# A change to a kernel

A Trainium2 kernel in raw Bass. Each change is traced through the code before it is run; then its result is given, and at the end why.

## The inputs

From the reference program:

~~~python
kernel_name = 'mk_adj_resnorm_d4_adj_r2_62e921'
~~~

The reference program's inputs, by name, type and shape:

~~~text
x: float32 [64, 128, 128]
adj: float32 [64, 128, 128]
L0_gnn_Wq: float32 [128, 128]
L0_gnn_Wk: float32 [128, 128]
L0_gnn_Wv: float32 [128, 128]
L1_gnn_W_l: float32 [128, 128]
L1_gnn_W_r: float32 [128, 128]
L1_gnn_w_attn: float32 [16]
L2_gnn_W1: float32 [256, 128]
L2_gnn_b1: float32 [128]
L2_gnn_W2: float32 [128, 128]
L2_gnn_b2: float32 [128]
L2_gnn_gamma: float32 [128]
L2_gnn_beta: float32 [128]
L3_gnn_weight: float32 [128, 128]
L3_gnn_bias: float32 [128]
~~~

## The kernel

This version passes the check below. Parts that the changes do not touch are left out, as marked.

~~~python
from contextlib import ExitStack
import concourse.bass as bass
from concourse import mybir
F32 = mybir.dt.float32
ALU = mybir.AluOpType
ACT = mybir.ActivationFunctionType
AX = mybir.AxisListType
P = 128
B = 64
HEADS = 8
HF = P // HEADS
SLOPE = 0.2
# ... lines 13 to 19 left out
TILES = 10
ECAP = TILES * P
CHUNK = 512
CHUNKS = -(-ECAP // CHUNK)
Q = 4
# ... lines 25 to 31 left out
class Steps:
    def __init__(self, eng, sem, base=0):
        self.eng, self.sem, self.base, self.n = eng, sem, base, 0
    def add(self, instruction):
        instruction.then_inc(self.sem, 1)
        self.n += 1
    def wait(self):
        self.eng.wait_ge(self.sem, self.base + self.n)
def layer0(nc, e):
    c = ExitStack()
    with c:
        def sb(name, shape, dt=F32):
            return c.enter_context(nc.sbuf_tensor("a_" + name, shape, dt))
        def sem(name):
            return c.enter_context(nc.semaphore("a_" + name))
        cur, ident = e.cur, e.ident
        xin = sb("xin", [P, 2, G, P])
# ... lines 49 to 56 left out
        top = sb("top", [P, 2, G])
# ... lines 58 to 62 left out
        res = sb("res", [P, G, P])
# ... lines 64 to 66 left out
        xT_mm, xT_ok, t_mm, t_ok, xv_mm, xv_ok, s_mm = (sem(k) for k in (
            "xT_mm", "xT_ok", "t_mm", "t_ok", "xv_mm", "xv_ok", "s_mm"))
        top_ok, ex_ok, pr_ok, prT_mm, prT_ok, o_mm, cen_ok, sq_ok = (sem(k) for k in (
            "top_ok", "ex_ok", "pr_ok", "prT_mm", "prT_ok", "o_mm", "cen_ok", "sq_ok"))
        res_ok, seq_f, seq_b = sem("res_ok"), sem("seq_f"), sem("seq_b")
# ... lines 72 to 84 left out
        with nc.Block() as block:
# ... lines 86 to 97 left out
            def _(pe):
                def front(n, b):
# ... lines 100 to 104 left out
                    m.then_inc(xT_mm, 1)
# ... lines 106 to 119 left out
                def back(n, b):
# ... lines 121 to 128 left out
                    if not (isinstance(n, int) and n == 0):
                        pe.wait_ge(res_ok, n)
                    for g in range(G):
                        m = pe.matmul(bO[:, P * g:P * g + P], prT[:, b, g, :], xv[:, b, g, :], start=True, stop=True)
                    m.then_inc(o_mm, 1)
                pipeline(pe, front, back)
            @block.scalar
            def _(act):
                def front(n, b):
                    act.wait_ge(xT_mm, n + 1)
                    if not isinstance(n, int) or n >= 2:
                        act.wait_ge(s_mm, n - 1)
                    act.copy(xT[:, b, :, :], grp(bX)).then_inc(xT_ok, 1)
                    act.wait_ge(xv_mm, n + 1)
                    if not isinstance(n, int) or n >= 2:
                        act.wait_ge(o_mm, n - 1)
                    act.copy(xv[:, b, :, :], grp(bV)).then_inc(xv_ok, 1)
# ... lines 146 to 151 left out
                def back(n, b):
                    act.wait_ge(prT_mm, n + 1)
                    act.copy(prT[:, b, :, :], grp(bP)).then_inc(prT_ok, 1)
                    act.wait_ge(cen_ok, n + 1)
                    for g in range(G):
# ... lines 157 to 160 left out
                        act.activation(junk[:, :], cur[:, n * G + g, :], ACT.Square,
                                       accum_out=e.sqsum[:, bass.ds(n * G + g, 1)]).then_inc(sq_ok, 1)
                pipeline(act, front, back)
            @block.vector
            def _(v):
                def front(n, b):
# ... lines 167 to 179 left out
                    v.tensor_reduce(top[:, b, :], sm[:, b, :, :], AX.X, ALU.max, negate=True).then_inc(top_ok, 1)
# ... lines 181 to 186 left out
                def back(n, b):
# ... lines 188 to 197 left out
                    v.wait_ge(o_mm, n + 1)
                    v.tensor_tensor(res[:, :, :], grp(bO), xin[:, b, :, :], ALU.add).then_inc(res_ok, 1)
                    v.wait_ge(res_ok, n + 1)
# ... lines 201 to 204 left out
                    v.tensor_tensor(cur[:, bass.ds(n * G, G), :], res[:, :, :],
                                    mean[:, :].unsqueeze(2).broadcast_to([P, G, P]), ALU.subtract).then_inc(cen_ok, 1)
# ... lines 207 to 211 left out
        def sem(name):
            return c.enter_context(nc.semaphore("p_" + name))
# ... lines 214 to 247 left out
def packed_buffers(nc, c, tag, slots):
# ... lines 249 to 251 left out
    def sem(name):
        return c.enter_context(nc.semaphore(tag + name))
# ... lines 254 to 257 left out
    s.after = sb("after", [P, ECAP])
    s.SI = sb("SI", [P, 2, ECAP], F32R)
    s.SJ = sb("SJ", [P, slots, ECAP], F32R)
    s.SIT = sb("SIT", [P, slots, TILES, P])
    s.xin = sb("xin", [P, 2, P])
    s.xT = sb("xT", [P, P])
    s.hi = sb("hi", [P, 2, 2 * P], F32R)
    s.lo = sb("lo", [P, 2, 2 * P], F32R)
    s.junk = sb("junk", [P, P])
# ... lines 267 to 273 stand in the diff
    s.si_ok = sem("si_ok")
    s.c_mm = sem("c_mm")
    s.sj_ok = sem("sj_ok")
    s.s_mm = sem("s_mm")
    s.sit_ok = sem("sit_ok")
    s.xT_mm = sem("xT_mm")
# ... lines 280 to 291 left out
def tiles(k):
    return range(4 * k, min(4 * k + 4, TILES))
def every_step(eng, step, extra):
    for pos in range(8):
        step(0, pos, False)
    with eng.Fori(1, B // 8 - 1) as K:
        for pos in range(8):
            step(K, pos, True)
    for n in range(B - 8, B + extra):
        step(n // 8, n % 8, False)
def load_adjacency(sp, e, s):
    for n in range(2):
        sp.dma_start(s.ain[:, n, :], e.adj_v[:, n, :]).then_inc(s.a_in[n], 16)
    with sp.Fori(1, B // 2) as k:
# ... lines 306 to 319 stand in the diff
    first, end = e.first[:, bass.ds(n, 1)], e.end[:, bass.ds(n, 1)]
    v.wait_ge(s.a_in[b], 16 * (4 * K + pos // 2) + 16)
    q.add(v.tensor_tensor_scan(s.number[:, :], e.ones[:, :], s.ain[:, b, :], first, ALU.mult, ALU.add))
    if late:
        v.wait_ge(s.c_mm, 3 * n - 3)
    q.wait()
    v.tensor_tensor(s.C[:, b, :], s.number[:, :], s.ain[:, b, :], ALU.mult).then_inc(s.c_ok, 1)
    q.add(v.tensor_scalar(s.after[:, :], e.number1[:, :], first, None, ALU.is_gt))
    if late:
        for sem in si_users:
            v.wait_ge(sem, 3 * n - 3)
    q.wait()
    v.scalar_tensor_tensor(s.SI[:, b, :], e.number1[:, :], end, s.after[:, :], ALU.is_le, ALU.mult).then_inc(s.si_ok, 1)
def split_low(v, s, ring, K, pos, late, hi_count):
    n = 8 * K + pos
    v.wait_ge(s.hi_ok, hi_count * n + hi_count)
    if late:
# ... lines 337 to 347 left out
def transpose_rows(pe, e, s, bank, pos, k):
    for j in tiles(k):
        m = pe.transpose(bank[:, P * (j - 4 * k):P * (j - 4 * k) + P], s.SI[:, pos % 2, P * j:P * j + P].bitcast(F32),
                         e.ident[:, :])
    m.then_inc(s.s_mm, 1)
def evacuate_rows(act, s, ring, K, pos):
    n = 8 * K + pos
    for k in range(CHUNKS):
        act.wait_ge(s.s_mm, 3 * n + k + 1)
        act.copy(s.SIT[:, pos % s.slots, tiles(k).start:tiles(k).stop, :],
                 ring[k][:, 0:width(k)].rearrange("p (j i) -> p j i", i=P)).then_inc(s.sit_ok, 1)
def gather_pairs(pe, s, bank, pos, k):
    w, cs, b = width(k), chunk(k), pos % 2
    pe.matmul(bank[:, 0:w], s.hi[:, b, 0:P], s.SJ[:, pos % s.slots, cs], start=True, stop=False)
# ... lines 362 to 367 stand in the diff
    z.add(v.tensor_scalar(s.mean[:, :], s.mean[:, :], 1.0 / P, None, ALU.mult))
    z.wait()
    v.tensor_tensor(e.cur[:, bass.ds(Q * i, Q), :], s.res[:, :, :], s.mean[:, :].unsqueeze(2).broadcast_to([P, Q, P]),
                    ALU.subtract).then_inc(s.cen_ok, 1)
def squares(act, e, s, i):
    act.wait_ge(s.cen_ok, i + 1)
    for q in range(Q):
        act.wait_ge(s.sq_ok, Q * i + q + 1)
        act.activation(s.junk[:, :], e.cur[:, Q * i + q, :], ACT.Square,
                       accum_out=e.sqsum[:, bass.ds(Q * i + q, 1)]).then_inc(s.sq_ok, 1)
def layer1_packed(nc, e):
    c = ExitStack()
    with c:
        def sb(name, shape, dt=F32):
            return c.enter_context(nc.sbuf_tensor("b_" + name, shape, dt))
        def sem(name):
            return c.enter_context(nc.semaphore("b_" + name))
        LAG = 5
        W = P + HEADS
        H = Q * HEADS
# ... lines 388 to 394 left out
        top = sb("top", [H, ECAP])
        aT = sb("aT", [P, 2, TILES, H])
        wt = sb("wt", [P, 2, TILES, W])
# ... lines 398 to 408 left out
        at_ok = sem("at_ok")
        g_mm = sem("g_mm")
        w_ok = sem("w_ok")
        wa_ok = sem("wa_ok")
        o_mm = sem("o_mm")
        os_ok = sem("os_ok")
        seq_c = sem("seq_c")
        ring = e.banks[0:3]
        bU = e.banks[3:5]
# ... lines 418 to 420 left out
        def prepared(n, inner):
            return inner or n + 1 < B
        def summed(n, inner):
            return inner or LAG <= n < B + LAG
        def softened(n, pos, inner):
            return pos % Q == 0 and (inner or Q <= n <= B)
        def finished(n, pos, inner):
            return pos % Q == 1 and (inner or n >= Q + LAG)
        def batches(K, pos):
            return 8 // Q * K + pos // Q
        def softmaxes(K, pos):
            return 8 // Q * K + (pos - LAG) // Q + 1
        def parity(pos):
            return ((pos - LAG) // Q) % 2
        with nc.Block() as block:
            @block.sync
            def _(sp):
                load_adjacency(sp, e, s)
            @block.gpsimd
            def _(pool):
# ... lines 441 to 458 stand in the diff
                pe.transpose(ring[0][:, 0:P], s.xin[:, 0, :], e.ident[:, :]).then_inc(s.xT_mm, 1)
                pe.wait_ge(s.xT_ok, 1)
                pe.matmul(ring[1][:, 0:2 * P], s.xT[:, :], e.WlrT[:, :, :], start=True, stop=True).then_inc(s.p_mm, 1)
                def step(K, pos, inner):
                    n = 8 * K + pos
                    m, ms = n - LAG, (pos - LAG) % 8
                    A, N, S = scored(n, inner), prepared(n, inner), summed(n, inner)
                    if A:
# ... lines 467 to 469 left out
                        if inner or n > LAG:
# ... lines 471 to 474 left out
                        if inner or n > LAG:
# ... lines 476 to 482 left out
                    if N:
                        pe.wait_ge(s.x_ok, n + 2)
                        pe.wait_ge(s.sit_ok, 3 * n + 1)
                        pe.transpose(ring[0][:, 0:P], s.xin[:, (pos + 1) % 2, :], e.ident[:, :]).then_inc(s.xT_mm, 1)
# ... lines 487 to 516 left out
                    if A:
                        if pos % Q == 1 and (inner or n > Q):
                            pe.wait_ge(at_ok, batches(K, pos))
                        gather(0)
                        gather(1)
                    if S:
                        pe.wait_ge(w_ok, 3 * m + 3)
                        pe.wait_ge(wa_ok, m + 1)
                        for j in range(TILES):
                            d = pe.matmul(ring[2][:, 0:W], s.SIT[:, ms, j, :], wt[:, (pos - LAG) % 2, j, :],
                                          start=(j == 0), stop=(j == TILES - 1))
                        d.then_inc(o_mm, 1)
# ... lines 529 to 535 left out
                    if softened(n, pos, inner):
                        i = batches(K, pos)
                        pe.wait_ge(ex_ok, i)
                        if A:
# ... lines 540 to 547 stand in the diff
            def _(act):
                def project(K, pos, late, reuse):
                    n = 8 * K + pos
                    act.wait_ge(s.xT_mm, n + 1)
                    act.copy(s.xT[:, :], ring[0][:, 0:P]).then_inc(s.xT_ok, 1)
                    act.wait_ge(s.p_mm, n + 1)
                    if late:
                        act.wait_ge(s.u_mm, 3 * n - 3)
                    act.copy(s.hi[:, pos % 2, :], ring[1][:, 0:2 * P]).then_inc(s.hi_ok, 1)
# ... lines 557 to 562 stand in the diff
                    m = n - LAG
                    i = batches(K, pos)
                    if softened(n, pos, inner):
                        act.wait_ge(e_mm, 3 * n)
# ... lines 567 to 578 stand in the diff
                            if inner or 3 * n + k >= 2:
                                act.wait_ge(v_ok, 3 * n + k - 1)
                            b = (pos + k) % 2
                            act.mul(t[:, b, 0:width(k)], bU[b][:, 0:width(k)], SLOPE).then_inc(t_ok, 1)
                    if summed(n, inner):
                        act.wait_ge(o_mm, m + 1)
                        if (pos - LAG) % Q == 0 and (inner or m >= Q):
                            act.wait_ge(s.cen_ok, i - 1)
                        act.copy(os[:, (pos - LAG) % Q, :], ring[2][:, 0:W]).then_inc(os_ok, 1)
                    if softened(n, pos, inner):
                        act.wait_ge(z_ok, i)
                        act.activation(top[:, :], top[:, :], ACT.Exp).then_inc(ex_ok, 1)
                        for h in range(2):
                            act.wait_ge(at_mm, 2 * i - 1 + h)
                            d = act.copy(aT[:, (pos // Q + 1) % 2, TILES // 2 * h:TILES // 2 * (h + 1), :],
                                         bU[(pos + CHUNKS + h) % 2][:, 0:TILES // 2 * H].rearrange("p (j c) -> p j c", c=H))
                        d.then_inc(at_ok, 1)
                    if finished(n, pos, inner):
                        squares(act, e, s, i - 2)
                every_step(act, step, LAG + 2)
            @block.vector
            def _(v):
                prepare_edges(v, e, s, 0, 0, False, ())
                split_low(v, s, ring, 0, 0, False, 2)
                def step(K, pos, inner):
# ... lines 604 to 610 left out
                    if prepared(n, inner):
                        prepare_edges(v, e, s, K, pos + 1, inner or n + 1 >= 2, (s.s_mm, e_mm))
                    if summed(n, inner):
                        v.wait_ge(at_ok, softmaxes(K, pos))
                        if inner or m >= 2:
                            v.wait_ge(o_mm, m - 1)
                        for k in range(CHUNKS):
                            r = len(tiles(k))
                            v.wait_ge(g_mm, 3 * m + k + 1)
                            att = aT[:, parity(pos), 4 * k:4 * k + r, HEADS * q:HEADS * (q + 1)]
                            v.tensor_tensor(wt[:, b, 4 * k:4 * k + r, 0:P].rearrange("p r (h f) -> p r h f", h=HEADS),
# ... lines 622 to 628 stand in the diff
                        z.add(v.tensor_tensor(s.res[:, :, :].rearrange("p q (h f) -> p q h f", h=HEADS),
                                              os[:, :, 0:P].rearrange("p q (h f) -> p q h f", h=HEADS),
                                              rden[:, :, :].unsqueeze(3).broadcast_to([P, Q, HEADS, HF]), ALU.mult))
# ... lines 632 to 639 stand in the diff
                    if scored(n, inner):
                        for k in range(CHUNKS):
                            v.wait_ge(t_ok, 3 * n + k + 1)
# ... lines 643 to 645 left out
                            v.tensor_tensor(vv[:, b, 0:w], bU[b][:, 0:w], t[:, b, 0:w], ALU.max).then_inc(v_ok, 1)
                    if softened(n, pos, inner):
                        z = Steps(v, seq_z, 3 * (i - 1))
                        v.wait_ge(es_ok, i)
                        v.wait_ge(pad_ok, 2)
                        z.add(v.tensor_tensor(mark[:, 1:ECAP], es[H:2 * H, 1:ECAP], es[H:2 * H, 0:ECAP - 1], ALU.subtract))
                        z.wait()
                        z.add(v.tensor_tensor_scan(run[:, :], mark[:, 0:ECAP], es[0:H, :], LOWEST, ALU.add, ALU.max))
# ... lines 654 to 659 left out
                        v.tensor_tensor(top[:, :], es[0:H, :], top[:, :], ALU.subtract).then_inc(z_ok, 1)
                every_step(v, step, LAG + 2)
def layer2_packed(nc, e):
    c = ExitStack()
    with c:
        def sb(name, shape, dt=F32):
            return c.enter_context(nc.sbuf_tensor("c_" + name, shape, dt))
        def sem(name):
            return c.enter_context(nc.semaphore("c_" + name))
# ... lines 669 to 672 left out
        z = sb("z", [P, 2, TILES, P])
# ... lines 674 to 678 left out
        root_ok = sem("root_ok")
        inv_ok = sem("inv_ok")
        z_ok = sem("z_ok")
# ... lines 682 to 688 stand in the diff
        bO = e.banks[7]
        def gathered(n, inner):
            return inner or n < B
        def prepared(n, inner):
            return inner or n + 1 < B
        def summed(n, inner):
            return inner or 1 <= n <= B
# ... lines 696 to 699 left out
        with nc.Block() as block:
            @block.sync
            def _(sp):
                load_adjacency(sp, e, s)
# ... lines 704 to 715 stand in the diff
                pe.transpose(ring[0][:, 0:P], s.xin[:, 0, :], e.ident[:, :]).then_inc(s.xT_mm, 1)
                pe.wait_ge(s.xT_ok, 1)
                pe.matmul(ring[1][:, 0:2 * P], s.xT[:, :], e.W1s[:, :, :], start=True, stop=True).then_inc(s.p_mm, 1)
                def step(K, pos, inner):
                    n = 8 * K + pos
                    A, N, S = gathered(n, inner), prepared(n, inner), summed(n, inner)
# ... lines 722 to 734 left out
                    if N:
                        pe.wait_ge(s.x_ok, n + 2)
                        pe.wait_ge(s.sit_ok, 3 * n + 1)
                        pe.transpose(ring[0][:, 0:P], s.xin[:, (pos + 1) % 2, :], e.ident[:, :]).then_inc(s.xT_mm, 1)
# ... lines 739 to 755 left out
                    if S:
# ... lines 757 to 764 left out
                        d.then_inc(o_mm, 1)
# ... lines 766 to 774 left out
                every_step(pe, step, 2)
            @block.scalar
            def _(act):
                def project(K, pos, late):
                    n = 8 * K + pos
                    act.wait_ge(s.xT_mm, n + 1)
                    act.copy(s.xT[:, :], ring[0][:, 0:P]).then_inc(s.xT_ok, 1)
                    act.wait_ge(s.p_mm, n + 1)
# ... lines 783 to 788 stand in the diff
                    def rectify(k):
                        b = (pos + k) % 2
                        act.wait_ge(s.u_mm, 3 * n + k + 1)
                        if inner or 3 * n + k >= 2:
                            act.wait_ge(y_mm, 3 * n + k - 1)
                        act.activation(h[:, b, 0:width(k)], bU[b][:, 0:width(k)], ACT.Relu,
                                       bias=e.b1c[:, 0:1]).then_inc(h_ok, 1)
                    def square(k):
                        b = (pos + k) % 2
                        act.wait_ge(y_mm, 3 * n + k + 1)
                        if inner or 3 * n + k >= 2:
                            act.wait_ge(sum_ok, 3 * n + k - 1)
                        act.activation(ysq[:, b, 0:width(k)], bY[b][:, 0:width(k)], ACT.Square).then_inc(ysq_ok, 1)
                    def root(k):
                        r = len(tiles(k))
# ... lines 804 to 809 stand in the diff
                        evacuate_rows(act, s, ring, K, pos)
                        rectify(0)
                        rectify(1)
                    if prepared(n, inner):
                        project(K, pos + 1, inner or n + 1 >= 2)
                    if gathered(n, inner):
                        square(0)
                        rectify(2)
                        square(1)
                        root(0)
                        square(2)
                        root(1)
                        root(2)
                    if finished(n, pos, inner):
                        squares(act, e, s, batches(K, pos) - 1)
                every_step(act, step, 2)
            @block.vector
            def _(v):
                prepare_edges(v, e, s, 0, 0, False, ())
                split_low(v, s, ring, 0, 0, False, 1)
                def step(K, pos, inner):
# ... lines 831 to 838 left out
                    def scale(k):
# ... lines 840 to 843 left out
                        v.tensor_tensor(z[:, pos % 2, 4 * k:4 * k + r, :], bY[b][:, 0:width(k)].rearrange("p (j f) -> p j f", f=P),
                                        var[:, b, 0:r].unsqueeze(2).broadcast_to([P, r, P]), ALU.mult).then_inc(z_ok, 1)
                    if gathered(n, inner):
                        if inner or n >= 2:
                            v.wait_ge(s.u_mm, 3 * n - 3)
                        number_edges(v, e, s, ring, K, pos)
                    if prepared(n, inner):
# ... lines 851 to 857 stand in the diff
                        q.add(v.tensor_tensor(bb[:, :, :], e.bet[:, :].unsqueeze(1).broadcast_to([P, Q, P]),
                                              e.deg[:, 0, bass.ds(Q * i, Q)].unsqueeze(2).broadcast_to([P, Q, P]), ALU.mult))
                        q.wait()
# ... lines 861 to 868 stand in the diff
                    if gathered(n, inner):
                        if inner or n >= 2:
                            v.wait_ge(o_mm, n - 1)
                        total(0)
                        total(1)
                        scale(0)
                        total(2)
                        scale(1)
                        scale(2)
                every_step(v, step, 2)
class Masks:
    pass
def dense_masks(nc, c, e):
# ... lines 882 to 893 left out
    with nc.Block() as block:
        @block.gpsimd
        def _(pool):
# ... lines 897 to 900 left out
            pool.affine_select(out=m.Rep[:, :, :], in_=m.Rep[:, :, :], compare_op=ALU.not_equal, fill=1.0,
                               base=0, pattern=[[-1, P], [0, HEADS]], channel_multiplier=1).then_inc(masks, 1)
            pool.affine_select(out=m.RepT[:, :, :], in_=m.RepT[:, :, :], compare_op=ALU.is_ge, fill=0.0,
                               base=0, pattern=[[P, NRT], [-HEADS, P]], channel_multiplier=1).then_inc(masks, 1)
            pool.wait_ge(masks, 5)
            pool.affine_select(out=m.RepT[:, :, :], in_=m.RepT[:, :, :], compare_op=ALU.is_ge, fill=0.0,
                               base=HEADS - 1, pattern=[[-P, NRT], [HEADS, P]], channel_multiplier=-1).then_inc(masks, 1)
        @block.tensor
        def _(pe):
            pe.transpose(banks[1][0:HEADS, 0:P], e.hsel[:, :], e.ident[:, :]).then_inc(heads_mm, 1)
# ... lines 911 to 913 left out
        def _(v):
            v.wait_ge(masks, 3)
            v.tensor_scalar(m.Wpad[:, P - HEADS:P], e.hsel[:, :], e.wcol[:, 0:1], None, ALU.mult)
            v.tensor_copy(rep8[:, :].rearrange("k (r h) -> k r h", h=HEADS),
                          e.ident[0:HEADS, 0:HEADS].unsqueeze(1).broadcast_to([HEADS, RT, HEADS])).then_inc(made, 1)
            v.wait_ge(heads_mm, 1)
            v.tensor_copy(hselT[:, :], banks[1][0:HEADS, 0:P]).then_inc(made, 1)
# ... lines 921 to 924 left out
def layer1_dense(nc, e):
    c = ExitStack()
    with c:
        def sb(name, shape, dt=F32):
            return c.enter_context(nc.sbuf_tensor("gb_" + name, shape, dt))
        def sem(name):
            return c.enter_context(nc.semaphore("gb_" + name))
        cur, ident = e.cur, e.ident
        ain = sb("ain", [P, P])
        xin = sb("xin", [P, P])
# ... lines 935 to 942 left out
        top = sb("top", [P, 1])
        ex = sb("ex", [P, P])
        den = sb("den", [P, 1])
        aT = sb("aT", [P, P])
        od = sb("od", [P, P])
        res = sb("res", [P, P])
        mean = sb("mean", [P, 1])
        junk = sb("junk", [P, P])
        (a_in, x_ok, xT_mm, xT_ok, g_mm, gT_ok, lk_ok, lk_used, e_mm, rep_mm, arep_ok, top_ok, ex_ok, a_ok, aT_mm, aT_ok,
         o_mm, od_ok, out_mm, cen_ok, sq_ok, seq_g, seq_s, seq_t) = (sem(k) for k in (
# ... lines 953 to 958 left out
        with nc.Block() as block:
# ... lines 960 to 966 left out
            def _(pe):
                with pe.Fori(0, B) as n:
                    pe.wait_ge(x_ok, n + 1)
                    pe.transpose(bX[:, 0:P], xin[:, :], ident[:, :]).then_inc(xT_mm, 1)
# ... lines 971 to 976 left out
                    for t in range(NRT):
# ... lines 978 to 989 left out
                        pe.transpose(bT[:, 0:P], ex[:, :], ident[:, :]).then_inc(aT_mm, 1)
                        pe.wait_ge(aT_ok, m + 1)
                        pe.matmul(bO[:, 0:P], aT[:, :], gr[:, :], start=True, stop=True).then_inc(o_mm, 1)
# ... lines 993 to 995 left out
            def _(act):
                with act.Fori(0, B) as n:
                    act.wait_ge(xT_mm, n + 1)
                    act.copy(xT[:, :], bX[:, 0:P]).then_inc(xT_ok, 1)
                    act.wait_ge(g_mm, n + 1)
                    act.copy(gT[:, :, :], bG[:, 0:2 * P].rearrange("p (a f) -> p a f", a=2)).then_inc(gT_ok, 1)
                    act.copy(gr[:, :], bG[:, 2 * P:3 * P]).then_inc(seq_g, 1)
                    act.wait_ge(seq_g, n + 1)
                    for t in range(NRT):
                        m = NRT * n + t
                        act.wait_ge(top_ok, m + 1)
                        act.activation(ex[:, :], sc[:, :], ACT.Exp, bias=top[:, 0:1], accum_out=den[:, 0:1]).then_inc(ex_ok, 1)
                        act.wait_ge(aT_mm, m + 1)
                        act.copy(aT[:, :], bT[:, 0:P]).then_inc(aT_ok, 1)
                    act.wait_ge(cen_ok, n + 1)
                    act.activation(junk[:, :], cur[:, n, :], ACT.Square, accum_out=e.sqsum[:, bass.ds(n, 1)]).then_inc(sq_ok, 1)
                    act.wait_ge(sq_ok, n + 1)
            @block.vector
            def _(v):
                with v.Fori(0, B) as n:
                    v.tensor_copy(xin[:, :], cur[:, n, :]).then_inc(x_ok, 1)
                    v.wait_ge(gT_ok, n + 1)
                    v.wait_ge(seq_g, n + 1)
                    for t in range(NRT):
                        m = NRT * n + t
                        for k in range(RT // RS):
# ... lines 1022 to 1033 left out
                            v.scalar_tensor_tensor(lk[:, b, :, :], u[:, b, :, :], SLOPE, u[:, b, :, :],
                                                   ALU.mult, ALU.max).then_inc(lk_ok, 1)
# ... lines 1036 to 1066 left out
def layer2_dense(nc, e):
    c = ExitStack()
    with c:
        def sb(name, shape, dt=F32):
            return c.enter_context(nc.sbuf_tensor("gc_" + name, shape, dt))
        def sem(name):
            return c.enter_context(nc.semaphore("gc_" + name))
        cur, ident = e.cur, e.ident
        ain = sb("ain", [P, P])
        aT = sb("aT", [P, P])
        xin = sb("xin", [P, P])
# ... lines 1078 to 1086 left out
        res = sb("res", [P, P])
# ... lines 1088 to 1196 left out
def layer3(nc, e):
    c = ExitStack()
    with c:
        def sb(name, shape, dt=F32):
            return c.enter_context(nc.sbuf_tensor("d_" + name, shape, dt))
        def sem(name):
            return c.enter_context(nc.semaphore("d_" + name))
        cur, ident = e.cur, e.ident
# ... lines 1205 to 1208 left out
        aT = sb("aT", [P, 2, G, P])
        gT = sb("gT", [P, 2, G, P])
        res = sb("res", [P, G, P])
# ... lines 1212 to 1214 left out
        self_ok, sum_ok, root_ok, xd_ok, aT_mm, aT_ok, g_mm, g_ok, o_mm, res_ok, cen_ok, sq_ok, seq_f, seq_b = (
# ... lines 1216 to 1230 left out
        with nc.Block() as block:
            @block.sync
            def _(sp):
                def load(n, b):
                    sp.dma_start(ain[:, b, :, :], e.adj_v[:, bass.ds(n * G, G), :]).then_inc(a_in[b], 16)
# ... lines 1236 to 1243 left out
            def _(pe):
# ... lines 1245 to 1258 left out
                def back(n, b):
                    pe.wait_ge(g_ok, n + 1)
                    if not (isinstance(n, int) and n == 0):
                        pe.wait_ge(res_ok, n)
                    for g in range(G):
                        m = pe.matmul(bO[:, P * g:P * g + P], gT[:, b, g, :], e.W3[:, :], start=True, stop=True)
                    m.then_inc(o_mm, 1)
                pipeline(pe, front, back)
            @block.scalar
            def _(act):
                def front(n, b):
# ... lines 1270 to 1274 left out
                    act.copy(aT[:, b, :, :], grp(bA)).then_inc(aT_ok, 1)
                    act.wait_ge(g_mm, n + 1)
                    if not isinstance(n, int) or n >= 2:
                        act.wait_ge(o_mm, n - 1)
                    act.copy(gT[:, b, :, :], grp(bG)).then_inc(g_ok, 1)
                def back(n, b):
                    act.wait_ge(cen_ok, n + 1)
                    for g in range(G):
                        if not (isinstance(n, int) and n == 0 and g == 0):
                            act.wait_ge(sq_ok, G * n + g)
                        act.activation(junk[:, :], cur[:, n * G + g, :], ACT.Square,
                                       accum_out=e.sqsum[:, bass.ds(n * G + g, 1)]).then_inc(sq_ok, 1)
                pipeline(act, front, back)
            @block.vector
            def _(v):
                def front(n, b):
                    q = Steps(v, seq_f, 5 * n)
                    v.wait_ge(a_in[b], 8 * (n - b) + 16)
                    v.tensor_tensor(ain[:, b, :, :], ain[:, b, :, :],
                                    ident[:, :].unsqueeze(1).broadcast_to([P, G, P]), ALU.add).then_inc(self_ok, 1)
# ... lines 1295 to 1308 left out
                    v.tensor_tensor(xd[:, b, :, :], cur[:, bass.ds(n * G, G), :],
                                    dg[:, b, :].unsqueeze(2).broadcast_to([P, G, P]), ALU.mult).then_inc(xd_ok, 1)
                def back(n, b):
                    q = Steps(v, seq_b, 4 * n)
                    v.wait_ge(o_mm, n + 1)
# ... lines 1314 to 1316 left out
                    v.tensor_tensor(res[:, :, :], res[:, :, :], cur[:, bass.ds(n * G, G), :], ALU.add).then_inc(res_ok, 1)
                    v.wait_ge(res_ok, n + 1)
# ... lines 1319 to 1325 left out
                    v.tensor_tensor(cur[:, bass.ds(n * G, G), :], res[:, :, :],
                                    mean[:, :].unsqueeze(2).broadcast_to([P, G, P]), ALU.subtract).then_inc(cen_ok, 1)
                    v.wait_ge(cen_ok, n + 1)
                pipeline(v, front, back)
def roots(nc, e, tag):
    c = ExitStack()
    with c:
        root_ok, rstd_ok = (c.enter_context(nc.semaphore(tag + k)) for k in ("root_ok", "rstd_ok"))
        with nc.Block() as block:
            @block.scalar
            def _(act):
                act.activation(e.rstd[:, :], e.sqsum[:, :], ACT.Sqrt, bias=e.eps[:, 0:1],
                               scale=1.0 / P).then_inc(root_ok, 1)
            @block.vector
            def _(v):
                v.wait_ge(root_ok, 1)
                v.reciprocal(e.rstd[:, :], e.rstd[:, :]).then_inc(rstd_ok, 1)
# ... lines 1343 to 1352 left out
def normalise(nc, e, tag, last=False):
    c = ExitStack()
    with c:
        root_ok, rstd_ok, scaled, stored = (c.enter_context(nc.semaphore(tag + k)) for k in (
            "root_ok", "rstd_ok", "scaled", "stored"))
        with nc.Block() as block:
            @block.scalar
            def _(act):
                act.activation(e.rstd[:, :], e.sqsum[:, :], ACT.Sqrt, bias=e.eps[:, 0:1],
                               scale=1.0 / P).then_inc(root_ok, 1)
            @block.vector
            def _(v):
                v.wait_ge(root_ok, 1)
                v.reciprocal(e.rstd[:, :], e.rstd[:, :]).then_inc(rstd_ok, 1)
                v.wait_ge(rstd_ok, 1)
                with v.Fori(0, NG) as n:
                    part = e.cur[:, bass.ds(n * G, G), :]
                    v.tensor_tensor(part, part, e.rstd[:, bass.ds(n * G, G)].unsqueeze(2).broadcast_to([P, G, P]),
                                    ALU.mult).then_inc(scaled, 1)
            @block.tensor
            def _(pe):
                pe.wait_ge(rstd_ok, 1)
            @block.gpsimd
            def _(pool):
                pool.wait_ge(rstd_ok, 1)
            @block.sync
            def _(sp):
                sp.wait_ge(rstd_ok, 1)
                if last:
                    with sp.Fori(0, NG) as n:
                        sp.wait_ge(scaled, n + 1)
# ... lines 1384 to 1390 stand in the diff
            return ctx.enter_context(nc.sbuf_tensor(name, shape, dt))
        def pb(name, shape, dt=F32):
            return ctx.enter_context(nc.psum_tensor(name, shape, dt))
        def sem(name):
            return ctx.enter_context(nc.semaphore(name))
# ... lines 1396 to 1398 left out
        cur = sb("cur", [P, B, P])
        sqsum = sb("sqsum", [P, B])
        rstd = sb("rstd", [P, B])
        eps = sb("eps", [P, 1])
        ident = sb("ident", [P, P])
# ... lines 1404 to 1425 left out
        general = sb("general", [P, 1], I32)
# ... lines 1427 to 1429 left out
        with ExitStack() as c0:
# ... lines 1431 to 1443 left out
            with nc.Block() as block:
                @block.sync
                def _(sp):
# ... lines 1447 to 1451 left out
                    sp.dma_start(W3[:, :], weight).then_inc(weights_in, 16)
# ... lines 1453 to 1460 left out
                def _(pool):
# ... lines 1462 to 1474 left out
                    pool.affine_select(out=hsel[:, :], in_=hsel[:, :], compare_op=ALU.is_ge, fill=0.0,
                                       base=0, pattern=[[-HF, HEADS]], channel_multiplier=1).then_inc(masks, 1)
                    pool.wait_ge(masks, 11)
                    pool.affine_select(out=hsel[:, :], in_=hsel[:, :], compare_op=ALU.is_ge, fill=0.0,
                                       base=HF - 1, pattern=[[HF, HEADS]], channel_multiplier=-1).then_inc(masks, 1)
                @block.tensor
                def _(pe):
# ... lines 1482 to 1486 left out
                    pe.transpose(banks[0][:, 3 * P:4 * P], raw[:, 4, :], ident[:, :]).then_inc(w_ready, 1)
                @block.vector
                def _(v):
# ... lines 1490 to 1503 left out
                    H = Q * HEADS
# ... lines 1505 to 1534 left out
        e.cur = cur
        e.sqsum = sqsum
        e.rstd = rstd
        e.eps = eps
        e.ident = ident
# ... lines 1540 to 1561 left out
        e.general = general
        e.wide = wide
        e.banks = banks
        e.x_v = x_v
        e.adj_v = adj_v
# ... lines 1567 to 1603 stand in the diff
_OUTS = [((B, P, P), 'float32')]
def kernel(**inputs):
    import numpy as _np
# ... lines 1607 to 1622 left out
~~~

## The check

Each version is built for the chip and then run in the instruction-level simulator with its race detector on. The run must end, and the outputs must be finite and agree with the reference within bounds. A version can fail by a data race, a semaphore race, a deadlock, NaN or inf, wrong values, a read of memory that it has not written, or a refusal by the build. The simulator fills memory that was never written with NaN and refuses most reads of bytes that still belong to an earlier tile. The race detector takes semaphore waits and drains, with what follows from them, as order. Queue order serves between TensorE's matmuls and transposes, except in the row-tile case below; on another engine it does not order a compute instruction's write after an earlier compute instruction's read, whatever the distance. It also counts as data races, when nothing orders them, two engines on one PSUM bank and 32-partition quadrant, reads included; two matmuls from different row tiles of one tiling mode into one bank and quadrant; and two Pool instructions in which different Q7 cores both read or both write the same 16 partitions, the cores being counted from each operand's start partition. A wait on an engine's compute instruction covers its earlier compute instructions. Most reads of SBUF or PSUM bytes last written under another tensor's name are refused, padding included.

## Change 1, to the kernel above

~~~diff
--- before.py
+++ after.py
@@ -267,7 +267,6 @@
     s.mean = sb("mean", [P, Q])
     s.res = sb("res", [P, Q, P])
     s.a_in = [sem(f"a_in{b}") for b in range(2)]
-    s.x_seq = sem("x_seq")
     s.x_ok = sem("x_ok")
     s.seq_p = sem("seq_p")
     s.c_ok = sem("c_ok")
@@ -306,14 +305,12 @@
         for b in range(2):
             sp.wait_ge(s.c_ok, 2 * k + b - 1)
             sp.dma_start(s.ain[:, b, :], e.adj_v[:, 2 * k + b, :]).then_inc(s.a_in[b], 16)
-def normalise_x(pool, e, s, K, pos, late):
+def normalise_x(act, e, s, K, pos, late):
     n = 8 * K + pos
-    part = e.cur[:, bass.ds(n, 1), :].rearrange("p a f -> p (a f)")
-    pool.tensor_tensor(part, part, e.rstd[:, bass.ds(n, 1)].broadcast_to([P, P]), ALU.mult).then_inc(s.x_seq, 1)
-    pool.wait_ge(s.x_seq, n + 1)
     if late:
-        pool.wait_ge(s.xT_mm, n - 1)
-    pool.tensor_copy(s.xin[:, pos % 2, :], part).then_inc(s.x_ok, 1)
+        act.wait_ge(s.xT_mm, n - 1)
+    act.activation(s.xin[:, pos % 2, :], e.cur[:, bass.ds(n, 1), :].rearrange("p a f -> p (a f)"), ACT.Copy,
+                   scale=e.rstd[:, bass.ds(n, 1)]).then_inc(s.x_ok, 1)
 def prepare_edges(v, e, s, K, pos, late, si_users):
     n, b = 8 * K + pos, pos % 2
     q = Steps(v, s.seq_p, 2 * n)
@@ -362,6 +359,12 @@
     pe.matmul(bank[:, 0:w], s.lo[:, b, 0:P], s.SJ[:, pos % s.slots, cs], start=False, stop=False)
     pe.matmul(bank[:, 0:w], s.hi[:, b, P:2 * P], s.SI[:, b, cs], start=False, stop=False)
     pe.matmul(bank[:, 0:w], s.lo[:, b, P:2 * P], s.SI[:, b, cs], start=False, stop=True).then_inc(s.u_mm, 1)
+def residual(v, e, s, z, i):
+    part = e.cur[:, bass.ds(Q * i, Q), :]
+    z.add(v.tensor_tensor(part, part, e.rstd[:, bass.ds(Q * i, Q)].unsqueeze(2).broadcast_to([P, Q, P]), ALU.mult))
+    z.wait()
+    z.add(v.tensor_tensor(s.res[:, :, :], s.res[:, :, :], part, ALU.add))
+    z.wait()
 def centre(v, e, s, z, i):
     z.add(v.tensor_reduce(s.mean[:, :], s.res[:, :, :], AX.X, ALU.add))
     z.wait()
@@ -441,18 +444,6 @@
                 pool.memset(s.junk[:, :], 0.0).then_inc(s.sq_ok, 1)
                 pool.memset(mark[:, 0:1], 0.0).then_inc(pad_ok, 1)
                 pool.memset(mark[:, ECAP:ECAP + 1], 0.0).then_inc(pad_ok, 1)
-                normalise_x(pool, e, s, 0, 0, False)
-                def step(K, pos, inner):
-                    n = 8 * K + pos
-                    m, b, q = n - LAG, (pos - LAG) % 2, (pos - LAG) % Q
-                    if prepared(n, inner):
-                        normalise_x(pool, e, s, K, pos + 1, inner or n >= 1)
-                    if summed(n, inner):
-                        pool.wait_ge(at_ok, softmaxes(K, pos))
-                        if inner or m >= 2:
-                            pool.wait_ge(o_mm, m - 1)
-                        pool.tensor_copy(wt[:, b, :, P:W], aT[:, parity(pos), :, HEADS * q:HEADS * (q + 1)]).then_inc(wa_ok, 1)
-                every_step(pool, step, LAG + 2)
             @block.tensor
             def _(pe):
                 pe.wait_ge(s.x_ok, 1)
@@ -540,8 +531,9 @@
                             pe.wait_ge(v_ok, 3 * n + 3)
                         for h in range(2):
                             for j in range(TILES // 2):
-                                d = pe.transpose(bU[(pos + CHUNKS + h) % 2][:, H * j:H * j + H],
-                                                 top[:, P * (TILES // 2 * h + j):P * (TILES // 2 * h + j) + P], e.ident[0:H, 0:H])
+                                d = pe.matmul(bU[(pos + CHUNKS + h) % 2][:, H * j:H * j + H],
+                                              top[:, P * (TILES // 2 * h + j):P * (TILES // 2 * h + j) + P],
+                                              e.ident[0:H, 0:H], start=True, stop=True)
                             d.then_inc(at_mm, 1)
                 every_step(pe, step, LAG + 2)
             @block.scalar
@@ -557,6 +549,7 @@
                     if reuse:
                         act.wait_ge(g_mm, 3 * n - 21)
                     act.copy(grs[:, pos % 8, :], ring[1][:, P:2 * P]).then_inc(s.hi_ok, 1)
+                normalise_x(act, e, s, 0, 0, False)
                 project(0, 0, False, False)
                 def step(K, pos, inner):
                     n = 8 * K + pos
@@ -567,12 +560,21 @@
                         if inner or n > Q:
                             act.wait_ge(z_ok, i - 1)
                         act.copy(es[:, :], bE[0:2 * H, 0:ECAP]).then_inc(es_ok, 1)
+                    if prepared(n, inner):
+                        normalise_x(act, e, s, K, pos + 1, inner or n + 1 >= 2)
                     if scored(n, inner):
                         if inner or n >= 8:
                             act.wait_ge(o_mm, n - 7)
                         evacuate_rows(act, s, ring, K, pos)
                     if prepared(n, inner):
                         project(K, pos + 1, inner or n + 1 >= 2, inner or n + 1 >= 8)
+                    if summed(n, inner):
+                        q = (pos - LAG) % Q
+                        act.wait_ge(at_ok, softmaxes(K, pos))
+                        if inner or m >= 2:
+                            act.wait_ge(o_mm, m - 1)
+                        act.copy(wt[:, (pos - LAG) % 2, :, P:W],
+                                 aT[:, parity(pos), :, HEADS * q:HEADS * (q + 1)]).then_inc(wa_ok, 1)
                     if scored(n, inner):
                         for k in range(CHUNKS):
                             act.wait_ge(s.u_mm, 3 * n + k + 1)
@@ -622,7 +624,7 @@
                                             ring[(k + 1) % 3][:, 0:P * r].rearrange("p (r h f) -> p r h f", r=r, h=HEADS),
                                             att.unsqueeze(3).broadcast_to([P, r, HEADS, HF]), ALU.mult).then_inc(w_ok, 1)
                     if finished(n, pos, inner):
-                        z = Steps(v, seq_c, 6 * (i - 2))
+                        z = Steps(v, seq_c, 7 * (i - 2))
                         v.wait_ge(os_ok, n - LAG)
                         z.add(v.reciprocal(rden[:, :, :], os[:, :, P:W]))
                         z.wait()
@@ -632,8 +634,7 @@
                         z.wait()
                         z.add(v.scalar_tensor_tensor(s.res[:, :, :], s.res[:, :, :], SLOPE, s.res[:, :, :], ALU.mult, ALU.max))
                         z.wait()
-                        z.add(v.tensor_tensor(s.res[:, :, :], s.res[:, :, :], e.cur[:, bass.ds(Q * (i - 2), Q), :], ALU.add))
-                        z.wait()
+                        residual(v, e, s, z, i - 2)
                         centre(v, e, s, z, i - 2)
                     if prepared(n, inner):
                         split_low(v, s, ring, K, pos + 1, inner or n + 1 >= 2, 2)
@@ -682,7 +683,6 @@
         o_mm = sem("o_mm")
         o_read = sem("o_read")
         seq_c = sem("seq_c")
-        res_ok = sem("res_ok")
         ring = e.banks[0:3]
         bU = e.banks[3:5]
         bY = e.banks[5:7]
@@ -704,12 +704,6 @@
             @block.gpsimd
             def _(pool):
                 pool.memset(s.junk[:, :], 0.0).then_inc(s.sq_ok, 1)
-                normalise_x(pool, e, s, 0, 0, False)
-                def step(K, pos, inner):
-                    n = 8 * K + pos
-                    if prepared(n, inner):
-                        normalise_x(pool, e, s, K, pos + 1, inner or n >= 1)
-                every_step(pool, step, 0)
             @block.tensor
             def _(pe):
                 pe.wait_ge(s.x_ok, 1)
@@ -783,6 +777,7 @@
                     if late:
                         act.wait_ge(s.u_mm, 3 * n - 3)
                     act.copy(s.hi[:, pos % 2, :], ring[1][:, 0:2 * P]).then_inc(s.hi_ok, 1)
+                normalise_x(act, e, s, 0, 0, False)
                 project(0, 0, False)
                 def step(K, pos, inner):
                     n = 8 * K + pos
@@ -804,6 +799,8 @@
                         act.wait_ge(sum_ok, 3 * n + k + 1)
                         sd = var[:, (pos + k) % 2, 0:r]
                         act.activation(sd, sd, ACT.Sqrt, bias=e.eps[:, 0:1], scale=1.0 / P).then_inc(root_ok, 1)
+                    if prepared(n, inner):
+                        normalise_x(act, e, s, K, pos + 1, inner or n + 1 >= 2)
                     if gathered(n, inner):
                         if inner or n >= 2:
                             act.wait_ge(o_mm, n - 1)
@@ -851,7 +848,7 @@
                         prepare_edges(v, e, s, K, pos + 1, inner or n + 1 >= 2, (s.s_mm, s.u_mm))
                     if finished(n, pos, inner):
                         i = batches(K, pos) - 1
-                        q = Steps(v, seq_c, 4 * i)
+                        q = Steps(v, seq_c, 6 * i)
                         v.wait_ge(o_mm, n - 1)
                         v.tensor_tensor(s.res[:, :, :], bO[:, :].rearrange("p (q f) -> p q f", f=P),
                                         e.gam[:, :].unsqueeze(1).broadcast_to([P, Q, P]), ALU.mult).then_inc(o_read, 1)
@@ -861,8 +858,7 @@
                         v.wait_ge(o_read, i + 1)
                         q.add(v.tensor_tensor(s.res[:, :, :], s.res[:, :, :], bb[:, :, :], ALU.add))
                         q.wait()
-                        v.tensor_tensor(s.res[:, :, :], s.res[:, :, :], e.cur[:, bass.ds(Q * i, Q), :], ALU.add).then_inc(res_ok, 1)
-                        v.wait_ge(res_ok, i + 1)
+                        residual(v, e, s, q, i)
                         centre(v, e, s, q, i)
                     if prepared(n, inner):
                         split_low(v, s, ring, K, pos + 1, inner or n + 1 >= 2, 1)
@@ -1384,7 +1380,7 @@
                         sp.dma_start(e.out_v[:, bass.ds(n * G, G), :], e.cur[:, bass.ds(n * G, G), :]).then_inc(stored, 16)
                     sp.wait_ge(stored, 16 * NG)
 def adjacency_stack(nc, x, adj, Wq, Wk, Wv, W_l, W_r, w_attn, W1, b1, W2, b2, gamma, beta,
-                    weight, bias, out, mode=None, tag=3):
+                    weight, bias, out):
     ctx = ExitStack()
     with ctx:
         def sb(name, shape, dt=F32):
@@ -1567,37 +1563,28 @@
         e.out_v = out_v
         layer0(nc, e)
         prepare(nc, e)
-        if mode is None:
-            flag = nc.values_load(general[0:1, 0:1], min_val=0, max_val=1)
-            before = nc.snapshot_sems()
-            with nc.If(flag > 0):
-                middle_general(nc, e)
-            nc.restore_sems(before)
-            with nc.Else():
-                middle_packed(nc, e)
-            nc.end_ifs()
-        elif mode:
+        flag = nc.values_load(general[0:1, 0:1], min_val=0, max_val=1)
+        before = nc.snapshot_sems()
+        with nc.If(flag > 0):
             middle_general(nc, e)
-        else:
-            middle_packed(nc, e, tag)
-        if tag == 3:
-            layer3(nc, e)
-            normalise(nc, e, "d_", last=True)
+        nc.restore_sems(before)
+        with nc.Else():
+            middle_packed(nc, e)
+        nc.end_ifs()
+        layer3(nc, e)
+        normalise(nc, e, "d_", last=True)
 def middle_general(nc, e):
     normalise(nc, e, "na_")
     layer1_dense(nc, e)
     normalise(nc, e, "nb_")
     layer2_dense(nc, e)
     normalise(nc, e, "nc_")
-def middle_packed(nc, e, tag=3):
+def middle_packed(nc, e):
     roots(nc, e, "ra_")
     layer1_packed(nc, e)
-    if tag == 1:
-        normalise(nc, e, "d_", last=True)
-        return
     roots(nc, e, "rb_")
     layer2_packed(nc, e)
-    normalise(nc, e, "nd_", last=(tag == 2))
+    normalise(nc, e, "nd_")
 _INS = ['x', 'adj', 'L0_gnn_Wq', 'L0_gnn_Wk', 'L0_gnn_Wv', 'L1_gnn_W_l', 'L1_gnn_W_r', 'L1_gnn_w_attn',
         'L2_gnn_W1', 'L2_gnn_b1', 'L2_gnn_W2', 'L2_gnn_b2', 'L2_gnn_gamma', 'L2_gnn_beta',
         'L3_gnn_weight', 'L3_gnn_bias']
~~~

### Trace

1. The hunks in order.
- `packed_buffers`: `s.x_seq` removed.
- `normalise_x`: moves from Pool to ScalarE as one ACTIVATE Copy with `scale=e.rstd[:, bass.ds(n, 1)]`. It reads `cur`, writes `s.xin`, increments `x_ok`, and no longer writes `cur`.
- `residual`: new VectorE helper that scales four graphs of `cur` in place and adds them to `s.res`, two `add`s.
- layer1 Pool: loop gone; only three memsets stay.
- layer1 PE: transposes of `top` become matmuls against `e.ident[0:H, 0:H]` into `bU`.
- layer1 ScalarE: `normalise_x` calls, and the copy `aT` to `wt[..., P:W]` with `wa_ok`.
- layer1 VectorE: `Steps` base 6 to 7; `residual` replaces one add.
- layer2: `res_ok` gone, Pool loop gone, ScalarE `normalise_x`, base 4 to 6, `residual`.
- Driver: `mode` and `tag` arguments removed.

2. `xin` slots. Graph g writes slot g % 2 after `act.wait_ge(s.xT_mm, n - 1)` with n = g. Graph 0 and graph 1 have no wait and write fresh slots. Graph 2 waits for 1, the transpose of graph 0. Graph 9 (K=1, pos=0 passes pos+1=1) waits for 8, the transpose of graph 7, which used slot 1. Graph 63 waits for 62, the transpose of graph 61. At pos 7 the argument is pos=8: n=8K+8, slot 0, consistent. The late condition `inner or n + 1 >= 2` is the old `n >= 1`. The slot reuse is ordered.

3. Does ScalarE block itself? At step n it waits for `xT_mm` at n, meaning graph n-1. `project` at step n-2 already waited `xT_mm` at n, so the count is present. PE's `pe.wait_ge(s.x_ok, n + 2)` is met by the call at step n, which precedes `evacuate_rows` and `project`. At the start `normalise_x(0)` precedes `project(0)`. No cycle.

4. Operand legality. The input is `[P,128]` fp32 in SBUF at a register offset, and `squares` already reads `cur` by register index. The scale is `[P,1]` fp32; the Trainium skill's ScalarE page allows scale as a per-partition pointer operand, for any function. Destination is SBUF. The result is `cur * rstd`, the same value.

5. `cur` ownership in layer1. VectorE now rescales graphs 4i..4i+3 while ScalarE reads `cur` for `xin`. Can the write come before the read? At n=9, i=batches(1,1)=2, so batch 0; `v.wait_ge(os_ok, n - LAG)` needs 4. ScalarE's fourth `os_ok` comes at step 8, after reading graphs 0..9 for `xin`; graphs 0..3 are long read. In the tail, n=69 gives batch 15 and `os_ok` 64, after every read. Ordered by that wait.

6. Is each graph scaled exactly once? `residual` touches each batch once, then `centre` overwrites it; `xin` takes its own scaled copy beforehand. In `residual`, `z.wait()` lies between the in-place product and the add, and two more waits in `centre` precede the overwrite of `cur`. `rstd` is not changed during the layer. No double scaling.

7. Step counts. Layer1: reciprocal, product, leaky, two in `residual`, two in `centre`: seven, base `7 * (i - 2)`. Layer2: `bb` product, add, two, two: six, base `6 * i`. Both match. The removed layer2 `res_ok` wait sat between the add and `centre`; `residual`'s final `z.wait()` covers that. The printed layer2 lines name no other user of `res_ok`.

8. Layer2 `cur`: at n=5, taking batch 0, `v.wait_ge(o_mm, n - 1)` needs 4, so graph 3 is summed. PE issued that after `x_ok` for graph 3 and ScalarE's later work, so the `xin` read is complete. `finished` is not printed; the wait value suffices for the step named.

9. The `wa` copy. At step 5, m=0, `softmaxes(0,5)`=1; ScalarE itself raised `at_ok` to 1 at the end of step 4. At step 8, m=3: 2+(-2)+1=1. At step 9, m=4: 2+(-1)+1=2, raised at step 8. At step 68, m=63: K=8, pos=4, 16+(-1)+1=16, raised at step 64. No self-wait remains open. `o_mm` m-1 was already passed the step before, where ScalarE waited for m.

10. On an engine other than TensorE, a compute instruction's write after an earlier compute instruction's read needs more than queue order. `aT` slot written at step 12 was read for m=0..3; ScalarE's `act.wait_ge(o_mm, m + 1)` at step 8 reached 4, and PE had waited `wa_ok` and `w_ok` before that product. `wt` columns 128..135 for m=2 wait `o_mm` 1. VectorE writes columns 0..127, disjoint. PE waits `wa_ok` m+1, incremented once per m.

11. PE products. Stationary `top[0:32, 128 columns]`, moving identity `[32,32]`, output 128 by 32: `top.T`. Five outputs of 32 columns share a bank, each `start=True, stop=True`; the PSUM page says `first_mm` clears bits and not data, so neighbours survive. Could an inf in `top` make 0*inf? `top` is exp of score minus maximum; lines 654-659 are left out, but the form bounds it by 1. Waits around `bU` are unchanged.

12. Removed Pool waits: `x_seq`, `xT_mm`, `at_ok`, `o_mm`. All three needed ones reappear on ScalarE. Memsets need none new.

13. First read of `e.rstd` by ScalarE. `roots` has VectorE run `v.reciprocal(...).then_inc(rstd_ok, 1)`, and the printed scalar body holds only the Sqrt. `normalise` gives explicit `rstd_ok` waits to PE, Pool and SP, not to ScalarE. Formerly ScalarE began with `xT_mm`, behind Pool; now it begins by reading `rstd` and writing `xin`. Is there an order? It must come from the end of `nc.Block()`. The printed code leans on that end elsewhere: the last `squares` increment of `sq_ok` is not waited for, and the next ScalarE instruction, in `roots`, reads `sqsum`. So a block's end at least settles its own engines' work. Whether it also joins engines is not shown, nor does the Trainium skill say; lines 1343-1352 are left out.

14. The driver now always takes the run-time branch, which `mode=None, tag=3` already took; `normalise(nc, e, "nd_")` keeps `last=False`. Same program.

15. Weighing. Slots, counts, values and loop waits all close. The riskiest new access is ScalarE's read of `e.rstd` on entering each packed layer; the line it rests on is the exit of `with nc.Block() as block` in `roots`. If that exit does not join VectorE to ScalarE, a data race comes first. The reliance found in step 13 favours a joining exit, so a pass is forecast, with a data race as the alternative.

Verdict before the run: it passes the check (chance of passing: 66 in 100).

### Result

The version passed the check.

## Why change 1 passed

A near version failed with a data race:

~~~text
RaceCondition: Single-core race (core 0)
READ(cur) without proper synchronization with prior op WRITE(cur) which is Pool instruction #345, but this READ is only synchronized with Pool instructions through #344.
Prior Instruction I-8191 :  PL TensorTensor wait:S[c_x_ok]>=64 out=[dt.float32@cur_set+8064:[[8192, 128], [1, 128]]] in=[dt.float32@cur_set+8064:[[8192, 128], [1, 128]], dt.float32@rstd_set+63:[[64, 128], [0, 128]]] op=AluOpType.mult  update:S[c_x_seq]++1
[cut]
~~~

From that version to this one (the hunks that bear on the fault; 11 others are left out):

~~~diff
--- before.py
+++ after.py
@@ -307,13 +306,10 @@
             sp.wait_ge(s.c_ok, 2 * k + b - 1)
             sp.dma_start(s.ain[:, b, :], e.adj_v[:, 2 * k + b, :]).then_inc(s.a_in[b], 16)
-def normalise_x(pool, e, s, K, pos, late):
+def normalise_x(act, e, s, K, pos, late):
     n = 8 * K + pos
-    part = e.cur[:, bass.ds(n, 1), :].rearrange("p a f -> p (a f)")
-    rstd = e.rstd[:, bass.ds(n, 1)].broadcast_to([P, P])
     if late:
-        pool.wait_ge(s.xT_mm, n - 1)
-    pool.tensor_tensor(s.xin[:, pos % 2, :], part, rstd, ALU.mult).then_inc(s.x_ok, 1)
-    pool.wait_ge(s.x_ok, n + 1)
-    pool.tensor_tensor(part, part, rstd, ALU.mult).then_inc(s.x_seq, 1)
+        act.wait_ge(s.xT_mm, n - 1)
+    act.activation(s.xin[:, pos % 2, :], e.cur[:, bass.ds(n, 1), :].rearrange("p a f -> p (a f)"), ACT.Copy,
+                   scale=e.rstd[:, bass.ds(n, 1)]).then_inc(s.x_ok, 1)
 def prepare_edges(v, e, s, K, pos, late, si_users):
     n, b = 8 * K + pos, pos % 2
@@ -364,4 +360,10 @@
     pe.matmul(bank[:, 0:w], s.hi[:, b, P:2 * P], s.SI[:, b, cs], start=False, stop=False)
     pe.matmul(bank[:, 0:w], s.lo[:, b, P:2 * P], s.SI[:, b, cs], start=False, stop=True).then_inc(s.u_mm, 1)
+def residual(v, e, s, z, i):
+    part = e.cur[:, bass.ds(Q * i, Q), :]
+    z.add(v.tensor_tensor(part, part, e.rstd[:, bass.ds(Q * i, Q)].unsqueeze(2).broadcast_to([P, Q, P]), ALU.mult))
+    z.wait()
+    z.add(v.tensor_tensor(s.res[:, :, :], s.res[:, :, :], part, ALU.add))
+    z.wait()
 def centre(v, e, s, z, i):
     z.add(v.tensor_reduce(s.mean[:, :], s.res[:, :, :], AX.X, ALU.add))
@@ -707,10 +705,4 @@
             def _(pool):
                 pool.memset(s.junk[:, :], 0.0).then_inc(s.sq_ok, 1)
-                normalise_x(pool, e, s, 0, 0, False)
-                def step(K, pos, inner):
-                    n = 8 * K + pos
-                    if prepared(n, inner):
-                        normalise_x(pool, e, s, K, pos + 1, inner or n >= 1)
-                every_step(pool, step, 0)
             @block.tensor
             def _(pe):
@@ -864,6 +859,5 @@
                         q.add(v.tensor_tensor(s.res[:, :, :], s.res[:, :, :], bb[:, :, :], ALU.add))
                         q.wait()
-                        v.tensor_tensor(s.res[:, :, :], s.res[:, :, :], e.cur[:, bass.ds(Q * i, Q), :], ALU.add).then_inc(res_ok, 1)
-                        v.wait_ge(res_ok, i + 1)
+                        residual(v, e, s, q, i)
                         centre(v, e, s, q, i)
                     if prepared(n, inner):
~~~

Likeliest to break is the in-place scaling of `e.cur`, which had to move without losing its order against other accesses.

In the near version Pool wrote `xin` with `.then_inc(s.x_ok, 1)`, then scaled `part` with `.then_inc(s.x_seq, 1)`. No printed line waits for that `x_seq`. A wait on an engine's compute instruction covers its earlier compute instructions, not its later ones, so `x_ok` covers a graph's scaling only once a later graph raises it. Graph 63 has none: the message shows `wait:S[c_x_ok]>=64`, offset 8064 = 63 × 128, and synchronization through #344 where #345 is needed. The reader is cut; likely it is layer2's VectorE add of `e.cur`. The kernel before the change scaled first, waited for `x_seq`, then raised `x_ok` on the copy.

Now VectorE scales in `residual` and its `z.wait()` precedes the add. ScalarE's earlier read of unscaled `cur` is kept ahead by `v.wait_ge(os_ok, n - LAG)` in layer1. In layer2 `v.wait_ge(o_mm, n - 1)` does it, through PE's `pe.wait_ge(s.x_ok, n + 2)`.

The deciding rule is from the check, and the message shows it.

On a chip. No chip run of this version is shown, and a pass in the simulator leaves that open.

The trace in hindsight. Steps 5, 6 and 8 decided it: the read of `cur` before the scaling, and `z.wait()` between the scaling and the add. 

Step 8 took batch 0 at n=5 with `finished` and layer2's `batches` left out. The printed waits support it: PE at step 3 waits for `x_ok` 5 before the fourth `o_mm`.

Step 13 left open whether the end of the block in `roots` orders VectorE's `reciprocal` before ScalarE's read of `e.rstd`, and it rested on left-out lines. The pass settles that an order exists for the race detector. It does not show which line gives it.

To carry over. When a scaling in place moves between engines, check that every reader of the scaled bytes is ordered after that write, by a wait on an increment made by it or a later compute instruction of its engine, or by a drain and what follows from it, above all for the last item, and that earlier readers of the unscaled bytes have finished.
